# Cross-attention with layer norms, followed by a top-2 mixture of eight experts

A Trainium2 kernel in raw Bass, and a series of changes to it. Each change is traced through the code, then its result is given.

Tokens are handled in units of two 128-row tiles, and a loop over frames runs ten items per frame on the tensor, vector and scalar engines, with neighbouring units in flight at different stages. Keys are stacked by DMA into `kst`, with selector rows and a mask row from row 96 on. The tensor engine scores them once for row maxima (`S1_BANKS`) and once for the softmax (`S2_BANKS`), then multiplies by the values into `PV_BANKS`. Meanwhile the scalar engine and Pool split the expert weights into high and low halves through two `W_stage` buffers, and Pool adds the output bias to `X`. After routing, tiles are gathered, passed through two expert layers and scatter-added. Counting semaphores order everything across engines.

## The inputs

The reference program's inputs, by name, type and shape:

~~~text
x: float32 [2, 1024, 256]
ctx_1024: float32 [2, 154, 256]
mask_BxS2_bf1: bool [2, 154]
g_xattn: float32 [1]
g_ffn: float32 [1]
L0_xattn_Wq: float32 [256, 256]
L0_xattn_bq: float32 [256]
L0_xattn_Wk: float32 [256, 256]
L0_xattn_bk: float32 [256]
L0_xattn_Wv: float32 [256, 256]
L0_xattn_bv: float32 [256]
L0_xattn_Wo: float32 [256, 256]
L0_xattn_bo: float32 [256]
L0_ffn_Wg: float32 [256, 8]
L0_ffn_W1: float32 [8, 256, 1024]
L0_ffn_b1: float32 [8, 1024]
L0_ffn_W2: float32 [8, 1024, 256]
L0_ffn_b2: float32 [8, 256]
~~~

## The kernel

This version passes the check below. Parts that the changes do not touch are left out, as marked.

~~~python
from contextlib import ExitStack
import concourse.bass as bass
import numpy as np
from concourse import mybir
P = 128
F32, F16, I32, U8 = mybir.dt.float32, mybir.dt.float16, mybir.dt.int32, mybir.dt.uint8
ALU = mybir.AluOpType
ACT = mybir.ActivationFunctionType
AX_X = mybir.AxisListType.X
N_HEADS = 16
TOP_K = 2
EPS = 1e-5
RSQRT_MAGIC = 0x5F3759DF
MASKED = -10000.0
TILES_PER_UNIT = 2
def build(nc, x, ctx, mask, g_xattn, g_ffn, wq, bq, wk, bk, wv, bv, wo, bo, wg, w1, b1, w2, b2, out):
    B, L, D = x.shape
    S = ctx.shape[1]
    E = wg.shape[1]
    F = w1.shape[2]
    N = B * L
    T = N // P
    HD = D // N_HEADS
    KC = D // P
    NPAIR = N_HEADS // 2
    UT = TILES_PER_UNIT * P
    U = N // UT
    UNITS_PER_BATCH = L // UT
    S2 = S - P
    SP = P + 32
    FC = F // P
    NT = (N * TOP_K + E * (P - 1)) // P
    TAB = NT + 2
    W_CHUNK = 1024
    W_SCALE = 64.0
    PLACES = 8
    LOOP = (NT - 5) // 2
    assert NT % 2 == 1
    assert D == 256 and HD == 16 and 0 < S2 <= 32 and E == 8
    ROW_ONE = 96
    ROW_MAX = 97
    ROWS = ROW_MAX + N_HEADS
    SCORE_SCALE = 1.0 / float(np.sqrt(HD))
    MASK_ADDEND = MASKED / SCORE_SCALE
    x_t = x.rearrange("b l d -> (b l) d").rearrange("(t p) d -> p t d", p=P)
    out_t = out[0:N, :].rearrange("(t p) d -> p t d", p=P)
    xn2_dram = nc.dram_tensor("xn2_scratch", [N, D], F32).ap()
    xn2_t = xn2_dram.rearrange("(t p) d -> p t d", p=P)
    es = ExitStack()
    with es:
        def sb(name, shape, dt=F32):
            return es.enter_context(nc.sbuf_tensor(name, shape, dt))
        def sem(name):
            return es.enter_context(nc.semaphore(name))
        X = sb("X", [P, T, D])
# ... lines 56 to 61 left out
        Z = sb("Z", [P, T, E])
# ... lines 63 to 139 left out
        bank = [es.enter_context(nc.psum_tensor(f"bank{i}", [P, 512], F32)) for i in range(8)]
        XT_BANKS, Y_BANKS, H_BANKS = bank[4:6], bank[6:8], (bank[0:2], bank[2:4])
        INIT_BANKS = (bank[0], bank[1], bank[3], bank[6])
# ... lines 143 to 172 left out
        ITEMS = NPAIR + 2
        MAX_ITEMS = 3
        FRAMES = range(-2, U + 1)
        def live(u):
            return 0 <= u < U
        A_USES = [(k, u + d) for u in FRAMES for k, d in (("xT", 2), ("attnT", -1), ("maxT", 1), ("xn2T", -1)) if live(u + d)]
        Q_USES = [(k, u + d) for u in FRAMES for k, d in (("q", 2), ("wo", -1), ("logits", -1)) if live(u + d)]
        a_nth = {use: n + 1 for n, use in enumerate(A_USES)}
        q_nth = {use: n + 1 for n, use in enumerate(Q_USES)}
        QST_PER_USE, MAX_PER_USE = 12 * 16, 2 * 16
        KST_LANDED, KST_MID_LANDED = 16 * 8 * 2 * KC, 16 * 8 * KC
        def item_heads(i):
            return ("pair", i if i < 4 else i - 1) if i % 5 != 4 else ("late", i // 5)
        chunks = [(w1[e, k * P:(k + 1) * P, :], W1H, W1L, (e * KC + k) * F) for e in range(E) for k in range(KC)]
        chunks += [(w2[e, k * P:(k + 4) * P, :].rearrange("(c p) d -> p c d", p=P), W2[:, 0, :], W2[:, 1, :], (e * FC + k) * D)
                   for e in range(E) for k in range(0, FC, 4)]
        W_SLOTS = {u: tuple(range(2 * (u + 3), ITEMS)) if u < 0 else (1, 2, 3, 4, 6, 7) for u in FRAMES}
        w_steps = [(u, i) for u in FRAMES for i in W_SLOTS[u]]
        assert len(w_steps) >= 2 * len(chunks)
        first_chunk = {u + 2: w_steps.index((u, W_SLOTS[u][0])) // 2 for u in FRAMES if live(u + 2)}
        bias_at = {n: u for u, n in first_chunk.items()}
        def stack_keys(engine, grp, src, c, landed):
            for r in range(8):
                row = 32 * grp + 16 * (r % 2)
                engine.dma_start(kst[row:row + 16, :, 4 * c + r // 2, r % 2, 0:S],
                                 src[16 * r:16 * r + 16, c, :].rearrange("p (b s) -> p b s", b=B)).then_inc(landed, 16)
        block = es.enter_context(nc.Block())
        @block.sync
        def _(sp):
# ... lines 202 to 214 left out
            for u in FRAMES:
                if live(u + 2):
                    v = u + 2
                    if v >= 3:
                        sp.wait_ge(s2_filled, ITEMS * (v - 2))
                    sp.wait_ge(q_high, v + 1)
                    for grp in (0, 2):
                        for r in range(4):
                            sp.dma_start(qst[v % 3][32 * grp:32 * grp + 32, r:NPAIR:4, :],
                                         qh[32 * r:32 * r + 32, :, :]).then_inc(qst_landed[v % 3], 16)
                    sp.wait_ge(q_free, q_nth["q", v])
                    for r in range(4):
                        sp.dma_start(qst[v % 3][32:64, r:NPAIR:4, :],
                                     ql[32 * r:32 * r + 32, :, :]).then_inc(qst_landed[v % 3], 16)
                if live(u + 1):
                    v = u + 1
                    sp.wait_ge(a_evac, a_nth["maxT", v])
                    for j in range(2):
                        sp.dma_start(qst[v % 3][ROW_MAX:ROWS, :, j * P:(j + 1) * P],
# ... lines 234 to 245 left out
        def _(pool):
            nc.gpsimd.memset(kst[:, 0, :, :, :], 0.0).then_inc(zeroed, 1)
            nc.gpsimd.memset(kst[:, 1, :, :, :], 0.0).then_inc(zeroed, 1)
            nc.gpsimd.memset(ident[:, :], 0.0).then_inc(zeroed, 1)
            nc.gpsimd.memset(pad_mask[:, :], 1.0).then_inc(zeroed, 1)
            pool.wait_ge(zeroed, 4)
            nc.gpsimd.affine_select(out=ident[:, :], in_=ident[:, :], compare_op=ALU.not_equal, fill=1.0, base=0,
                                    pattern=[[-1, P]], channel_multiplier=1).then_inc(consts_made, 1)
            for j in range(4):
                pool.wait_ge(consts_made, j + 1)
                part = pad_mask[32 * j:32 * j + 32, :]
                nc.gpsimd.affine_select(out=part, in_=part, compare_op=ALU.is_ge, fill=0.0, base=S2 - 1,
                                        pattern=[[0, 1]], channel_multiplier=-1).then_inc(consts_made, 1)
            pool.wait_ge(consts_made, 5)
            for b in range(B):
                if b:
                    pool.wait_ge(select_made, b)
                sel = kst[ROW_ONE:ROW_ONE + 32, b, :, :, 0:S].rearrange("p n a s -> p (n a) s")
                nc.gpsimd.affine_select(out=sel, in_=sel, compare_op=ALU.not_equal, fill=1.0, base=-1,
                                        pattern=[[-1, N_HEADS], [0, S]], channel_multiplier=1).then_inc(select_made, 1)
            def load(n):
                src = chunks[n][0]
                dst = W_stage[n % 2][:, :]
                if len(src.shape) == 3:
                    dst = dst.rearrange("p (c d) -> p c d", c=4)
                pool.dma_start(dst, src).then_inc(w_staged[n % 2], 16)
            load(0)
            load(1)
            for c in range(KC):
                pool.wait_ge(kv_made, 2 * c + 1)
                stack_keys(pool, 1, kh, c, kst_mid_landed)
            pool.wait_ge(select_made, B)
            pool.wait_ge(bo_gated, 1)
            for n, (_, high, low, at) in enumerate(chunks):
                stage = W_stage[n % 2]
                if n in bias_at:
                    u = bias_at[n]
                    pool.wait_ge(ln1_done, u + 1)
                    nc.gpsimd.tensor_tensor(X[:, 2 * u:2 * u + 2, :], X[:, 2 * u:2 * u + 2, :],
                                            bias_o[:, :].unsqueeze(1).broadcast_to([P, 2, D]), ALU.add).then_inc(x_biased, 1)
                pool.wait_ge(w_high, n + 1)
                if n == E * KC:
                    pool.wait_ge(kst_late_made, 1)
                nc.gpsimd.tensor_tensor(low[:, at:at + W_CHUNK], stage[:, :], high[:, at:at + W_CHUNK], ALU.subtract).then_inc(w_ready, 1)
                if n + 2 < len(chunks):
                    pool.wait_ge(w_ready, n + 1)
                    load(n + 2)
            pool.wait_ge(q_free, len(Q_USES))
            pool.wait_ge(xn2_stored, 16 * U)
            nc.gpsimd.memset(ones[:, :], 1.0).then_inc(consts2_made, 1)
            nc.gpsimd.memset(before[:, :], 1.0).then_inc(consts2_made, 1)
            nc.gpsimd.memset(lower[:, :, :], 1.0).then_inc(consts2_made, 1)
            pool.wait_ge(consts2_made, 3)
            nc.gpsimd.affine_select(out=before[:, :], in_=before[:, :], compare_op=ALU.is_gt, fill=0.0, base=0,
                                    pattern=[[1, P]], channel_multiplier=-1).then_inc(consts2_made, 1)
# ... lines 301 to 307 left out
            def gather(t, par):
                pool.wait_ge(cols_made, t + 1)
                pool.sem_inc(gather_issued, 1)
                nc.gpsimd.indirect_dma_start(out=xg[par][:, :], out_offset=None, in_=xn2_dram,
                                             in_offset=bass.IndirectOffsetOnAxis(ap=gather_col[par][:, 0:1], axis=0)
                                             ).then_inc(gathered[par], 16)
            def scatter(t, par, first=False):
                pool.wait_ge(y_made, t + 1)
                if not first:
                    pool.wait_ge(scattered, 16 * t)
                pool.sem_inc(scatter_issued, 1)
                nc.gpsimd.indirect_dma_start(out=out, out_offset=bass.IndirectOffsetOnAxis(ap=scatter_col[par][:, 0:1], axis=0),
                                             in_=y_sb[par][:, :], in_offset=None, compute_op=ALU.add).then_inc(scattered, 16)
            gather(0, 0)
            gather(1, 1)
            for t in range(2, 5):
                pool.wait_ge(xt_filled, t - 1)
                gather(t, t % 2)
            pool.wait_ge(init_stored, 16 * 5)
            def two_tiles(t, first=False):
                for d in range(2):
                    pool.wait_ge(xt_filled, t + (d + 3))
                    gather(t + (d + 4), 1 - d)
                    scatter(t + (d - 1), d, first=first and d == 0)
# ... lines 332 to 334 left out
            for t in range(NT - 3, NT):
                scatter(t, t % 2)
            pool.wait_ge(scattered, 16 * NT)
            for par in range(2):
                pool.wait_ge(gathered[par], 16 * ((TAB + 1 - par) // 2))
        BIAS_DMAS = 10
        @block.scalar
        def _(act):
# ... lines 343 to 355 left out
            for n in (0, 2, 4, 6):
# ... lines 357 to 363 left out
                ins.then_inc(setup_evac_act, 1)
            act.wait_ge(select_made, 2)
            act.wait_ge(mask_made, 1)
            for b in range(B):
                nc.scalar.activation(kst[ROW_ONE:ROW_ONE + 1, b, :, :, 0:S].rearrange("p n a s -> p (n a) s"),
                                     mask_f[ROW_ONE:ROW_ONE + 1, b * S:(b + 1) * S].unsqueeze(1).broadcast_to([1, N_HEADS, S]),
                                     ACT.Copy, scale=-MASK_ADDEND, bias=MASK_ADDEND).then_inc(mask_row_made, 1)
            def weights_high(n, part):
                _, high, _, at = chunks[n]
                stage = W_stage[n % 2]
                if part == 0:
                    act.wait_ge(w_staged[n % 2], 16 * (n // 2 + 1))
                    nc.scalar.activation(high[:, at:at + W_CHUNK], stage[:, :], ACT.Copy, scale=W_SCALE)
                else:
                    nc.scalar.activation(stage[:, :], stage[:, :], ACT.Copy, scale=W_SCALE).then_inc(w_high, 1)
            for u in FRAMES:
                for i in range(ITEMS):
# ... lines 381 to 407 left out
                    if i == 6 and live(u + 1):
                        v = u + 1
                        act.wait_ge(a_filled, a_nth["maxT", v])
                        if v >= 1:
                            act.wait_ge(max_landed[(v - 1) % 3], MAX_PER_USE * ((v - 1) // 3 + 1))
                        nc.scalar.activation(negmaxT[:, :], A_BANK[0:2 * N_HEADS, 0:P], ACT.Copy).then_inc(a_evac, 1)
                    if i in W_SLOTS[u]:
                        n, part = divmod(w_steps.index((u, i)), 2)
                        if n < len(chunks):
                            weights_high(n, part)
                    if i == 8 and live(u - 1):
                        v = u - 1
                        act.wait_ge(a_filled, a_nth["xn2T", v])
                        if v >= 1:
                            act.wait_ge(q_filled, q_nth["logits", v - 1])
                        nc.scalar.activation(xn2T[:, :, :, :].rearrange("p j c t -> p (j c t)"), A_BANK[:, :], ACT.Copy).then_inc(a_evac, 1)
            act.wait_ge(q_free, len(Q_USES))
            act.wait_ge(xn2_stored, 16 * U)
# ... lines 426 to 429 left out
            def to_high(t, par):
                act.wait_ge(xt_filled, t + 1)
                nc.scalar.activation(xh[par][:, :], XT_BANKS[par][:, 0:KC * P], ACT.Copy).then_inc(xh_made, 1)
            def gelu(t, par, warm=True):
                column = act.value_load(bias_col[0:1, bass.ds(t, 1)], min_val=0, max_val=(E - 1) * FC)
                if warm:
                    act.wait_ge(hl_made, 2 * t - 2)
                for half in range(2):
                    act.wait_ge(h_filled, 2 * t + half + 1)
                    for m in range(FC // 2 * half, FC // 2 * (half + 1)):
                        ins = nc.scalar.activation(h32[par][:, m * P:(m + 1) * P], H_BANKS[par][half][:, m % 4 * P:(m % 4 + 1) * P],
                                                   ACT.Gelu_apprx_tanh, scale=1.0 / W_SCALE, bias=b1T[:, bass.ds(column + m, 1)])
                    ins.then_inc(gelu_done, 1)
# ... lines 443 to 448 left out
            def two_tiles(t):
                to_high(t + 2, 1)
                gelu(t + 1, 0)
                to_high(t + 3, 0)
                gelu(t + 2, 1)
# ... lines 454 to 458 left out
        def _(dve):
            steps = [0]
            def step(ins):
                steps[0] += 1
                ins.then_inc(dve_step, 1)
                dve.wait_ge(dve_step, steps[0])
# ... lines 465 to 501 left out
                                    ALU.add).then_inc(v_made, 1)
            dve.wait_ge(kv_filled, 4)
            for b in range(B):
                for j in range(4):
                    rows = slice(32 * j, 32 * j + 32)
                    ins = nc.vector.scalar_tensor_tensor(
                        out=v_b[rows, b, :, j, 0:HD],
                        in0=bank[3][rows, b * D:(b + 1) * D].rearrange("p (q j d) -> p q j d", q=4, j=4)[:, :, j, :],
                        scalar=pad_mask[rows, 0:1],
                        in1=bias_v_pad[rows, :].rearrange("p (q j d) -> p q j d", q=4, j=4)[:, :, j, :],
                        op0=ALU.mult, op1=ALU.add)
            ins.then_inc(v_made, 1)
            def row_stats(src, n, stats, mv, var, rstd, newton, half_bits):
                for j in range(n):
                    ins = nc.vector.bn_stats(stats[:, j, :], src[:, j, :])
                step(ins)
                for j in range(n):
                    ins = nc.vector.bn_aggr(mv[:, j, :], stats[:, j, :])
                step(ins)
                step(nc.vector.tensor_scalar(var[:, :], mv[:, :, 1], EPS, None, ALU.add))
                step(nc.vector.tensor_scalar(half_bits[:, :], var[:, :].bitcast(I32), 1, None, ALU.logical_shift_right))
                nc.vector.tensor_scalar(var[:, :], var[:, :], -0.5, None, ALU.mult)
                step(nc.vector.tensor_scalar(rstd[:, :].bitcast(I32), half_bits[:, :], -1, RSQRT_MAGIC, ALU.mult, ALU.add))
                for _ in range(3):
                    step(nc.vector.tensor_tensor(newton[:, :], rstd[:, :], rstd[:, :], ALU.mult))
                    step(nc.vector.tensor_tensor(newton[:, :], newton[:, :], var[:, :], ALU.mult))
                    step(nc.vector.scalar_tensor_tensor(out=rstd[:, :], in0=newton[:, :], scalar=1.5, in1=rstd[:, :], op0=ALU.add, op1=ALU.mult))
            def normalise(dst, src, mv, rstd):
                for j in range(2):
                    ins = nc.vector.tensor_scalar(dst[:, j, :], src[:, j, :], mv[:, j, 0:1], rstd[:, j:j + 1], ALU.subtract, ALU.mult)
                return ins
            def layernorm1(v):
                if v >= 1:
                    dve.wait_ge(a_filled, a_nth["xT", v - 1])
                normalise(xn, X[:, 2 * v:2 * v + 2, :], mv1[:, 2 * v:2 * v + 2, :], rstd1[:, 2 * v:2 * v + 2]).then_inc(ln1_done, 1)
            for u in range(U):
                dve.wait_ge(x_loaded[u], 16)
            row_stats(X, T, stats1, mv1, var1, rstd1, newton1, half_bits1)
            layernorm1(0)
            for u in FRAMES:
                for i in range(ITEMS):
                    if i == 0 and live(u - 1):
                        v = u - 1
                        dve.wait_ge(pv_done, ITEMS * (v + 1))
                        if v >= 1:
                            dve.wait_ge(a_filled, a_nth["attnT", v - 1])
                        pv = [PV_BANKS[j][:, 0:N_HEADS * (HD + 1)].rearrange("p (h d) -> p h d", h=N_HEADS) for j in range(2)]
                        for j in range(2):
# ... lines 550 to 555 left out
                    if live(u + 1):
                        for n in range(MAX_ITEMS * i, min(MAX_ITEMS * (i + 1), 2 * NPAIR)):
                            g = 2 * NPAIR * (u + 1) + n
                            dve.wait_ge(s1_filled, g + 1)
                            nc.vector.reduce_max(rowmax[:, 2 * n:2 * n + 2],
                                                 S1_BANKS[g % 2][:, 0:2 * S].rearrange("p (a s) -> p a s", a=2),
                                                 AX_X).then_inc(rowmax_done, 1)
                    if i == 2 and live(u + 2):
                        v = u + 2
                        dve.wait_ge(q_high, v + 1)
                        if v >= 1:
                            dve.wait_ge(qst_landed[(v - 1) % 3], QST_PER_USE * ((v - 1) // 3 + 1))
                        for c in range(KC):
                            ins = nc.vector.scalar_tensor_tensor(out=ql[:, c, :], in0=Q_BANK[:, c * UT:(c + 1) * UT], scalar=bias_q[:, c:c + 1],
                                                                 in1=qh[:, c, :], op0=ALU.add, op1=ALU.subtract)
                        ins.then_inc(q_free, 1)
                    if i == 4 and live(u - 1):
                        v = u - 1
                        dve.wait_ge(q_filled, q_nth["wo", v])
                        dve.wait_ge(x_biased, v + 1)
                        unit = X[:, 2 * v:2 * v + 2, :].rearrange("p j d -> p (j d)")
                        nc.vector.scalar_tensor_tensor(out=unit, in0=Q_BANK[:, :], scalar=tanh_g[:, 0:1], in1=unit,
                                                       op0=ALU.mult, op1=ALU.add).then_inc(q_free, 1)
                    if i == 5 and live(u + 1):
                        v = u + 1
                        dve.wait_ge(rowmax_done, 2 * NPAIR * (v + 1))
                        if v >= 1:
                            dve.wait_ge(a_filled, a_nth["maxT", v - 1])
                        nc.vector.tensor_scalar(negmax[:, :], rowmax[:, :], -1.0, None, ALU.mult).then_inc(negmax_done, 1)
                    if i == 5 and live(u - 1):
                        v = u - 1
                        dve.wait_ge(q_free, q_nth["wo", v])
                        if v >= 1:
                            dve.wait_ge(xn2_stored, 16 * v)
                            dve.wait_ge(a_filled, a_nth["xn2T", v - 1])
                        unit = X[:, 2 * v:2 * v + 2, :]
                        row_stats(unit, 2, stats, mv, var, rstd, newton, half_bits)
                        normalise(xn2, unit, mv, rstd).then_inc(ln2_done, 1)
                    if i == 7 and live(u + 3):
                        layernorm1(u + 3)
                    if i == 9 and u == FRAMES[0]:
                        dve.wait_ge(kst_landed, KST_LANDED)
                        dve.wait_ge(kst_mid_landed, KST_MID_LANDED)
                        dve.wait_ge(mask_row_made, B)
                        nc.vector.tensor_copy(kst_late[:, :, :, :].rearrange("p b n (a s) -> p (b n a) s", a=2),
                                              kst[:, :, :, :, P:SP].rearrange("p b n a s -> p (b n a) s")).then_inc(kst_late_made, 1)
                    if i == 9 and live(u - 1):
                        v = u - 1
                        dve.wait_ge(q_filled, q_nth["logits", v])
                        nc.vector.tensor_copy(Z[:, 2 * v:2 * v + 2, :].rearrange("p j e -> p (j e)"), Q_BANK[:, 0:2 * E]).then_inc(q_free, 1)
            dve.wait_ge(exp_z_made, 1)
            step(nc.vector.tensor_scalar(exp_z[:, :, :], exp_z[:, :, :], 1.0, None, ALU.add))
            step(nc.vector.reciprocal(sig[:, :, :], exp_z[:, :, :]))
            mine = sig[:, :, :].unsqueeze(3).broadcast_to([P, T, E, E])
            other = sig[:, :, :].unsqueeze(2).broadcast_to([P, T, E, E])
            nc.vector.tensor_tensor(ahead[:, :, :, :], other, mine, ALU.is_gt)
            step(nc.vector.tensor_tensor(tie[:, :, :, :], other, mine, ALU.is_equal))
            dve.wait_ge(consts2_made, 9)
# ... lines 614 to 642 left out
            M = TOP_K * T
# ... lines 644 to 660 left out
            nc.vector.scalar_tensor_tensor(out=scatter_tab[:, :], in0=empty[:, :], scalar=spare_row[:, 0:1], in1=token_m1[:, :],
                                           op0=ALU.mult, op1=ALU.add).then_inc(tables_made, 1)
            def cols(t, par, warm=True):
                if warm:
                    dve.wait_ge(scattered, 16 * (t - 1))
                nc.vector.tensor_copy(scatter_col[par][:, :], scatter_tab[:, bass.ds(t, 1)])
            def gather_cols(t, par, wait):
                if wait is not None:
                    dve.wait_ge(gathered[par], wait)
                nc.vector.tensor_copy(gather_col[par][:, :], gather_tab[:, bass.ds(t, 1)]).then_inc(cols_made, 1)
            def to_low(t, par):
                dve.wait_ge(xh_made, t + 1)
                nc.vector.tensor_tensor(xl[par][:, :], XT_BANKS[par][:, 0:KC * P], xh[par][:, :], ALU.subtract).then_inc(xl_made, 1)
            def split_h(t, par, half, warm=True):
                cut = slice(FC // 2 * P * half, FC // 2 * P * (half + 1))
                dve.wait_ge(gelu_done, 2 * t + half + 1)
                if warm and half == 0:
                    dve.wait_ge(y_filled, t - 1)
                nc.vector.tensor_copy(hh[par][:, cut], h32[par][:, cut]).then_inc(hh_made, 1)
                dve.wait_ge(hh_made, 2 * t + half + 1)
                nc.vector.tensor_tensor(hl[par][:, cut], h32[par][:, cut], hh[par][:, cut], ALU.subtract).then_inc(hl_made, 1)
            def weigh_y(t, par, warm=True):
                dve.wait_ge(y_filled, t + 1)
                cols(t, par, warm)
                gate = gate_tab[:, bass.ds(t, 1)]
                nc.vector.tensor_scalar(y_sb[par][:, :], Y_BANKS[par][:, 0:D], gate, None, ALU.mult).then_inc(y_half_made, 1)
                dve.wait_ge(y_half_made, t + 1)
                nc.vector.scalar_tensor_tensor(out=y_sb[par][:, :], in0=Y_BANKS[par][:, D:2 * D], scalar=gate, in1=y_sb[par][:, :],
                                               op0=ALU.mult, op1=ALU.add).then_inc(y_made, 1)
# ... lines 690 to 705 left out
            split_h(1, 1, 0, warm=False)
            def iteration(t, par, wait, warm=True):
                weigh_y(t - 1, 1 - par, warm=warm)
                gather_cols(t + 4, par, wait)
                split_h(t, par, 1)
                to_low(t + 2, par)
                split_h(t + 1, 1 - par, 0)
            def two_tiles(t, first=False):
                iteration(t, 1, 8 * (t + 1) + 16, warm=not first)
                iteration(t + 1, 0, 8 * (t + 1) + 32, warm=not first)
# ... lines 716 to 725 left out
        def _(pe):
# ... lines 727 to 739 left out
            pe.wait_ge(bias_loaded, 16 * BIAS_DMAS)
            nc.tensor.transpose(bank[6][:, 0:E * FC], b1_nat[:, :], ident[0:E * FC, 0:E * FC]).then_inc(setup_filled, 1)
            pe.wait_ge(setup_evac_act, 4)
            pe.wait_ge(setup_evac_dve, 3)
# ... lines 744 to 757 left out
            ins.then_inc(kv_filled, 1)
            def a_use(kind, v):
                n = a_nth[kind, v]
                if n >= 2:
                    pe.wait_ge(a_evac, n - 1)
            def q_use(kind, v):
                n = q_nth[kind, v]
                if n >= 2:
                    pe.wait_ge(q_free, n - 1)
            def softmax_v(g):
                u, i = divmod(g, ITEMS)
                kind, n = item_heads(i)
                b = u // UNITS_PER_BATCH
                pe.wait_ge(exp_done, g + 1)
                if i == 0:
                    if u >= 1:
                        pe.wait_ge(attn_normed, 2 * u)
                    else:
                        pe.wait_ge(v_made, 2)
                for j in range(2):
                    for a in range(2):
                        lhs = probs[:, g % 3, a, j * P:(j + 1) * P]
                        if kind == "pair":
                            h = 2 * n + a
                            dst, rhs = PV_BANKS[j][:, h * (HD + 1):(h + 1) * (HD + 1)], v_a[:, b, h, :]
                        else:
                            q = 2 * n + a
                            dst, rhs = PV_BANKS[j][:, 4 * q * (HD + 1):4 * (q + 1) * (HD + 1)], v_b[:, b, q, :, :].rearrange("p j d -> p (j d)")
                        ins = nc.tensor.matmul(dst, lhs, rhs, start=(i == 0 and a == 0), stop=(kind == "late"), skip_group_check=True)
                ins.then_inc(pv_done, 1)
            def max_scores(v, n):
                b = v // UNITS_PER_BATCH
                g = 2 * NPAIR * v + n
                j, p = divmod(n, NPAIR)
                if n == 0:
                    pe.wait_ge(qst_landed[v % 3], QST_PER_USE * (v // 3 + 1))
                    if v == 0:
                        pe.wait_ge(kst_landed, KST_LANDED)
                        pe.wait_ge(kst_mid_landed, KST_MID_LANDED)
                        pe.wait_ge(mask_row_made, B)
                if g >= 2:
                    pe.wait_ge(rowmax_done, g - 1)
                nc.tensor.matmul(S1_BANKS[g % 2][:, 0:2 * S].rearrange("p (a s) -> p a s", a=2), qst[v % 3][0:ROW_MAX, p, j * P:(j + 1) * P],
                                 kst[0:ROW_MAX, b, p, :, 0:S], start=True, stop=True).then_inc(s1_filled, 1)
            for u in FRAMES:
                for i in range(ITEMS):
                    if i == 0 and live(u - 1):
                        softmax_v(ITEMS * u - 1)
                    if live(u):
                        g = ITEMS * u + i
                        b = u // UNITS_PER_BATCH
                        kind, n = item_heads(i)
                        if g >= 2:
                            pe.wait_ge(exp_done, g - 1)
                        if i == 0:
                            pe.wait_ge(max_landed[u % 3], MAX_PER_USE * (u // 3 + 1))
                        if g == 4:
                            pe.wait_ge(kst_late_made, 1)
                        dst = S2_BANKS[g % 2]
                        if kind == "pair":
                            for a in range(2):
                                ins = nc.tensor.matmul(dst[:, a * UT:(a + 1) * UT], kst[0:ROWS, b, n, a, 0:P], qst[u % 3][0:ROWS, n, :],
                                                       start=True, stop=True)
                        else:
                            for p in range(4 * n, 4 * n + 4):
                                half, q = p % 2, (p // 2) % 2
                                ins = nc.tensor.matmul(dst[64 * half:64 * half + 64, q * UT:(q + 1) * UT], kst_late[0:ROWS, b, p, :],
                                                       qst[u % 3][0:ROWS, p, :], start=True, stop=True)
                        ins.then_inc(s2_filled, 1)
                    n = MAX_ITEMS * i
                    if live(u + 1):
                        for m in range(n, min(n + 2, 2 * NPAIR)):
                            max_scores(u + 1, m)
                    if i >= 1 and live(u):
                        softmax_v(ITEMS * u + i - 1)
                    if live(u + 1):
                        for m in range(n + 2, min(n + MAX_ITEMS, 2 * NPAIR)):
                            max_scores(u + 1, m)
                    if i == 0 and live(u + 2):
                        v = u + 2
                        a_use("xT", v)
                        pe.wait_ge(ln1_done, v + 1)
                        for c in range(KC):
                            for j in range(2):
                                ins = nc.tensor.transpose(A_BANK[:, c * UT + j * P:c * UT + (j + 1) * P], xn[:, j, c * P:(c + 1) * P], ident[:, :])
                        ins.then_inc(a_filled, 1)
                    if i == 1 and live(u + 2):
                        v = u + 2
                        q_use("q", v)
                        pe.wait_ge(a_evac, a_nth["xT", v])
                        for c in range(KC):
                            for k in range(KC):
                                ins = nc.tensor.matmul(Q_BANK[:, c * UT:(c + 1) * UT], WT_qo[:, 0, k, c * P:(c + 1) * P], xnT[:, k, :], start=(k == 0), stop=(k == KC - 1))
                        ins.then_inc(q_filled, 1)
                    if i == 2 and live(u - 1):
                        v = u - 1
                        a_use("attnT", v)
                        pe.wait_ge(attn_normed, 2 * (v + 1))
                        for j in range(2):
                            for c in range(KC):
                                ins = nc.tensor.transpose(A_BANK[:, (j * KC + c) * P:(j * KC + c + 1) * P], attn[:, j, c * P:(c + 1) * P], ident[:, :])
                        ins.then_inc(a_filled, 1)
                    if i == 3 and live(u - 1):
                        v = u - 1
                        q_use("wo", v)
                        pe.wait_ge(a_evac, a_nth["attnT", v])
                        for j in range(2):
                            for c in range(KC):
                                ins = nc.tensor.matmul(Q_BANK[:, j * D:(j + 1) * D], attnT[:, j, c, :], WT_qo[:, 1, c, :], start=(c == 0), stop=(c == KC - 1))
                        ins.then_inc(q_filled, 1)
                    if i == 6 and live(u + 1):
                        v = u + 1
                        a_use("maxT", v)
                        pe.wait_ge(negmax_done, v + 1)
                        nc.tensor.transpose(A_BANK[0:2 * N_HEADS, 0:P], negmax[:, :], ident[:, :]).then_inc(a_filled, 1)
                    if i == 8 and live(u - 1):
                        v = u - 1
                        a_use("xn2T", v)
                        pe.wait_ge(ln2_done, v + 1)
                        for j in range(2):
                            for c in range(KC):
                                ins = nc.tensor.transpose(A_BANK[:, (j * KC + c) * P:(j * KC + c + 1) * P], xn2[:, j, c * P:(c + 1) * P], ident[:, :])
                        ins.then_inc(a_filled, 1)
                    if i == 9 and live(u - 1):
                        v = u - 1
                        q_use("logits", v)
                        pe.wait_ge(a_evac, a_nth["xn2T", v])
                        for j in range(2):
                            for c in range(KC):
                                ins = nc.tensor.matmul(Q_BANK[:, j * E:(j + 1) * E], xn2T[:, j, c, :], wg_sb[:, c, :], start=(c == 0), stop=(c == KC - 1))
                        ins.then_inc(q_filled, 1)
            pe.wait_ge(consts2_made, 5)
            pe.wait_ge(chosen_made, 1)
# ... lines 891 to 909 left out
            for u in range(U):
# ... lines 911 to 914 left out
                ins.then_inc(init_filled, 1)
            def turn(t, par, nth, warm=True):
                pe.wait_ge(gathered[par], nth)
                if warm:
                    pe.wait_ge(xl_made, t - 1)
                for c in range(KC):
                    ins = nc.tensor.transpose(XT_BANKS[par][:, c * P:(c + 1) * P], xg[par][:, c * P:(c + 1) * P], ident[:, :])
                ins.then_inc(xt_filled, 1)
            def weights_of(t):
                return pe.value_load(weight_col[0:1, bass.ds(t, 1)], min_val=0, max_val=(E - 1) * KC * F)
            def layer1(t, par, m, base, warm=True):
                half = m // (FC // 2)
                if warm and m % (FC // 2) == 0:
# ... lines 928 to 936 left out
                if m % (FC // 2) == FC // 2 - 1:
                    ins.then_inc(h_filled, 1)
            def layer2(t, par, m, base, warm=True):
                if warm and m == 0:
                    pe.wait_ge(y_made, t - 1)
                if m % (FC // 2) == 0:
                    pe.wait_ge(hl_made, 2 * t + m // (FC // 2) + 1)
                cut = slice(m * P, (m + 1) * P)
                both = W2[:, :, bass.ds(base + m * D, D)]
                nc.tensor.matmul(Y_BANKS[par][:, :].rearrange("p (v d) -> p v d", v=2), hh[par][:, cut], both,
                                 start=(m == 0), stop=(m == FC - 1), skip_group_check=True)
                ins = nc.tensor.matmul(Y_BANKS[par][:, 0:D], hl[par][:, cut], both[:, 0, :], start=False, stop=(m == FC - 1), skip_group_check=True)
                if m == FC - 1:
                    ins.then_inc(y_filled, 1)
            def both_layers(t, par, base, next_base, warm1=True, warm2=True):
                pe.wait_ge(xl_made, t + 2)
                for m in range(FC):
                    layer1(t + 1, 1 - par, m, next_base, warm=warm1)
                    layer2(t, par, m, base, warm=warm2)
# ... lines 956 to 966 left out
            def two_tiles(t, base, first=False):
                turn(t + 2, 1, 8 * (t + 1) + 16)
                next_base = weights_of(t + 1)
                both_layers(t, 1, base, next_base, warm2=not first)
                turn(t + 3, 0, 8 * (t + 1) + 32)
                last_base = weights_of(t + 2)
                both_layers(t + 1, 0, next_base, last_base)
                pe.reg_mov(weights_carried, last_base)
# ... lines 975 to 981 left out
_INS = ["x", "ctx_1024", "mask_BxS2_bf1", "g_xattn", "g_ffn", "L0_xattn_Wq", "L0_xattn_bq", "L0_xattn_Wk", "L0_xattn_bk",
        "L0_xattn_Wv", "L0_xattn_bv", "L0_xattn_Wo", "L0_xattn_bo", "L0_ffn_Wg", "L0_ffn_W1", "L0_ffn_b1", "L0_ffn_W2", "L0_ffn_b2"]
def kernel(**inputs):
# ... lines 985 to 990 left out
    for name in _INS:
# ... lines 992 to 995 left out
        args.append(nc.dram_tensor(f"in_{name}", a.shape, _mybir.dt.from_np(a.dtype), kind="ExternalInput").ap())
    B, L, D = inputs["x"].shape
    args.append(nc.dram_tensor("out_rows", (B * L + P, D), _mybir.dt.float32, kind="ExternalOutput").ap())
# ... lines 999 to 1002 left out
~~~

## The check

Each version is built for the chip and then run in the instruction-level simulator with its race detector on. The run must end, and the outputs must be finite and agree with the reference within bounds. A version can fail by a data race (a PSUM bank conflict among them), a semaphore race, a deadlock, NaN or inf, wrong values, a read of memory that it has not written, or a refusal by the build. The simulator fills memory that was never written with NaN and refuses most reads of bytes that still belong to an earlier tile.

## Change 1, to the kernel above

This one passes the check and is taken as given; a later change starts from it.

~~~diff
--- before.py
+++ after.py
@@ -274,7 +274,6 @@
             for c in range(KC):
                 pool.wait_ge(kv_made, 2 * c + 1)
                 stack_keys(pool, 1, kh, c, kst_mid_landed)
-            pool.wait_ge(select_made, B)
             pool.wait_ge(bo_gated, 1)
             for n, (_, high, low, at) in enumerate(chunks):
                 stage = W_stage[n % 2]
@@ -511,6 +510,11 @@
                         in1=bias_v_pad[rows, :].rearrange("p (q j d) -> p q j d", q=4, j=4)[:, :, j, :],
                         op0=ALU.mult, op1=ALU.add)
             ins.then_inc(v_made, 1)
+            dve.wait_ge(kst_landed, KST_LANDED)
+            dve.wait_ge(kst_mid_landed, KST_MID_LANDED)
+            dve.wait_ge(mask_row_made, B)
+            nc.vector.tensor_copy(kst_late[:, :, :, :].rearrange("p b n (a s) -> p (b n a) s", a=2),
+                                  kst[:, :, :, :, P:SP].rearrange("p b n a s -> p (b n a) s")).then_inc(kst_late_made, 1)
             def row_stats(src, n, stats, mv, var, rstd, newton, half_bits):
                 for j in range(n):
                     ins = nc.vector.bn_stats(stats[:, j, :], src[:, j, :])
@@ -593,12 +597,6 @@
                         normalise(xn2, unit, mv, rstd).then_inc(ln2_done, 1)
                     if i == 7 and live(u + 3):
                         layernorm1(u + 3)
-                    if i == 9 and u == FRAMES[0]:
-                        dve.wait_ge(kst_landed, KST_LANDED)
-                        dve.wait_ge(kst_mid_landed, KST_MID_LANDED)
-                        dve.wait_ge(mask_row_made, B)
-                        nc.vector.tensor_copy(kst_late[:, :, :, :].rearrange("p b n (a s) -> p (b n a) s", a=2),
-                                              kst[:, :, :, :, P:SP].rearrange("p b n a s -> p (b n a) s")).then_inc(kst_late_made, 1)
                     if i == 9 and live(u - 1):
                         v = u - 1
                         dve.wait_ge(q_filled, q_nth["logits", v])
~~~

## Change 2, on top of change 1

~~~diff
--- before.py
+++ after.py
@@ -783,24 +783,24 @@
                             dst, rhs = PV_BANKS[j][:, 4 * q * (HD + 1):4 * (q + 1) * (HD + 1)], v_b[:, b, q, :, :].rearrange("p j d -> p (j d)")
                         ins = nc.tensor.matmul(dst, lhs, rhs, start=(i == 0 and a == 0), stop=(kind == "late"), skip_group_check=True)
                 ins.then_inc(pv_done, 1)
-            def max_scores(v, n):
-                b = v // UNITS_PER_BATCH
-                g = 2 * NPAIR * v + n
-                j, p = divmod(n, NPAIR)
-                if n == 0:
-                    pe.wait_ge(qst_landed[v % 3], QST_PER_USE * (v // 3 + 1))
-                    if v == 0:
-                        pe.wait_ge(kst_landed, KST_LANDED)
-                        pe.wait_ge(kst_mid_landed, KST_MID_LANDED)
-                        pe.wait_ge(mask_row_made, B)
-                if g >= 2:
-                    pe.wait_ge(rowmax_done, g - 1)
-                nc.tensor.matmul(S1_BANKS[g % 2][:, 0:2 * S].rearrange("p (a s) -> p a s", a=2), qst[v % 3][0:ROW_MAX, p, j * P:(j + 1) * P],
-                                 kst[0:ROW_MAX, b, p, :, 0:S], start=True, stop=True).then_inc(s1_filled, 1)
             for u in FRAMES:
                 for i in range(ITEMS):
-                    if i == 0 and live(u - 1):
-                        softmax_v(ITEMS * u - 1)
+                    if i == 0 and live(u + 2):
+                        v = u + 2
+                        a_use("xT", v)
+                        pe.wait_ge(ln1_done, v + 1)
+                        for c in range(KC):
+                            for j in range(2):
+                                ins = nc.tensor.transpose(A_BANK[:, c * UT + j * P:c * UT + (j + 1) * P], xn[:, j, c * P:(c + 1) * P], ident[:, :])
+                        ins.then_inc(a_filled, 1)
+                    if i == 1 and live(u + 2):
+                        v = u + 2
+                        q_use("q", v)
+                        pe.wait_ge(a_evac, a_nth["xT", v])
+                        for c in range(KC):
+                            for k in range(KC):
+                                ins = nc.tensor.matmul(Q_BANK[:, c * UT:(c + 1) * UT], WT_qo[:, 0, k, c * P:(c + 1) * P], xnT[:, k, :], start=(k == 0), stop=(k == KC - 1))
+                        ins.then_inc(q_filled, 1)
                     if live(u):
                         g = ITEMS * u + i
                         b = u // UNITS_PER_BATCH
@@ -822,31 +822,25 @@
                                 ins = nc.tensor.matmul(dst[64 * half:64 * half + 64, q * UT:(q + 1) * UT], kst_late[0:ROWS, b, p, :],
                                                        qst[u % 3][0:ROWS, p, :], start=True, stop=True)
                         ins.then_inc(s2_filled, 1)
-                    n = MAX_ITEMS * i
                     if live(u + 1):
-                        for m in range(n, min(n + 2, 2 * NPAIR)):
-                            max_scores(u + 1, m)
-                    if i >= 1 and live(u):
+                        v = u + 1
+                        b = v // UNITS_PER_BATCH
+                        for n in range(MAX_ITEMS * i, min(MAX_ITEMS * (i + 1), 2 * NPAIR)):
+                            g = 2 * NPAIR * v + n
+                            j, p = divmod(n, NPAIR)
+                            if n == 0:
+                                pe.wait_ge(qst_landed[v % 3], QST_PER_USE * (v // 3 + 1))
+                                if v == 0:
+                                    pe.wait_ge(kst_landed, KST_LANDED)
+                                    pe.wait_ge(mask_row_made, B)
+                            if g >= 2:
+                                pe.wait_ge(rowmax_done, g - 1)
+                            nc.tensor.matmul(S1_BANKS[g % 2][:, 0:2 * S].rearrange("p (a s) -> p a s", a=2), qst[v % 3][0:ROW_MAX, p, j * P:(j + 1) * P],
+                                             kst[0:ROW_MAX, b, p, :, 0:S], start=True, stop=True).then_inc(s1_filled, 1)
+                    if i == 0 and live(u - 1):
+                        softmax_v(ITEMS * u - 1)
+                    elif i >= 1 and live(u):
                         softmax_v(ITEMS * u + i - 1)
-                    if live(u + 1):
-                        for m in range(n + 2, min(n + MAX_ITEMS, 2 * NPAIR)):
-                            max_scores(u + 1, m)
-                    if i == 0 and live(u + 2):
-                        v = u + 2
-                        a_use("xT", v)
-                        pe.wait_ge(ln1_done, v + 1)
-                        for c in range(KC):
-                            for j in range(2):
-                                ins = nc.tensor.transpose(A_BANK[:, c * UT + j * P:c * UT + (j + 1) * P], xn[:, j, c * P:(c + 1) * P], ident[:, :])
-                        ins.then_inc(a_filled, 1)
-                    if i == 1 and live(u + 2):
-                        v = u + 2
-                        q_use("q", v)
-                        pe.wait_ge(a_evac, a_nth["xT", v])
-                        for c in range(KC):
-                            for k in range(KC):
-                                ins = nc.tensor.matmul(Q_BANK[:, c * UT:(c + 1) * UT], WT_qo[:, 0, k, c * P:(c + 1) * P], xnT[:, k, :], start=(k == 0), stop=(k == KC - 1))
-                        ins.then_inc(q_filled, 1)
                     if i == 2 and live(u - 1):
                         v = u - 1
                         a_use("attnT", v)
@@ -863,12 +857,12 @@
                             for c in range(KC):
                                 ins = nc.tensor.matmul(Q_BANK[:, j * D:(j + 1) * D], attnT[:, j, c, :], WT_qo[:, 1, c, :], start=(c == 0), stop=(c == KC - 1))
                         ins.then_inc(q_filled, 1)
-                    if i == 6 and live(u + 1):
+                    if i == 5 and live(u + 1):
                         v = u + 1
                         a_use("maxT", v)
                         pe.wait_ge(negmax_done, v + 1)
                         nc.tensor.transpose(A_BANK[0:2 * N_HEADS, 0:P], negmax[:, :], ident[:, :]).then_inc(a_filled, 1)
-                    if i == 8 and live(u - 1):
+                    if i == 7 and live(u - 1):
                         v = u - 1
                         a_use("xn2T", v)
                         pe.wait_ge(ln2_done, v + 1)
~~~

The change reorders the tensor engine's items within each frame, inlines max_scores, issues two transposes one item earlier and drops the kst_mid_landed wait. Two things are to be checked: whether every rowmax_done count awaited at item 0 can be reached before softmax_v(ITEMS * u - 1) increments pv_done, and whether another wait orders the kst_mid_landed DMAs before the first S1_BANKS matmul reads kst.

When frame 1 starts, units 0 and 1 have each had 16 reductions, so `rowmax_done` is 32. `softmax_v(0)` to `softmax_v(8)` ran in frame 0, so `pv_done` is 9. Unit 2 exists, since 32 chunks need 64 `w_steps` and so `U` of at least 8.

At item 0 of frame 1 the tensor engine now issues scores g = 32, 33 and 34 before `softmax_v(ITEMS * u - 1)`. Their `pe.wait_ge(rowmax_done, g - 1)` asks for 31, 32 and 33, and count 33 is the reduction of g = 32. The vector engine opens that item with `dve.wait_ge(pv_done, ITEMS * (v + 1))`, which is 10 for v = 0, ahead of that `reduce_max`. Count 10 comes from `softmax_v(9)`, which stands behind g = 34. Matmuls start in program order (the Trainium skill, "TensorE: Matmul & The Clock Gate"), so the circle is closed.

For `kst_mid_landed`, the vector copy waits for 256 before `layernorm1(0)` posts `ln1_done`. The tensor engine awaits `ln1_done` at 1 in frame -2, before any `S1_BANKS` matmul, so that order holds. The tensor and vector engines never get past item 0 of frame 1.

Verdict: it deadlocks.

Result: the version deadlocked.

~~~text
DeadlockException: Deadlock detected!
simulate(): machine quiescent with 36 timeline(s) still parked — deadlock:
  core 0 I-153: parked on SemWait { wait: SyncWait { sync_type: semaphore, id: 134, ant_name: Some("q_high"), wait_mode: sem_ge_imm, wait_value: Some(4), wait_reg: None }, receive_overhead_ns: 0 }
  core 0 I-1818: parked on SemWait { wait: SyncWait { sync_type: semaphore, id: 147, ant_name: Some("pv_done"), wait_mode: sem_ge_imm, wait_value: Some(10), wait_reg: None }, receive_overhead_ns: 7 }
  core 0 I-1819: parked on DeviceAcquire { device: Engine { engine: DVE, component: WAIT_STAGE }, role: OTHER, parts: DeviceParts { mask: 65535, mode: 0 } }
  core 0 I-1821: parked on DeviceAcquire { device: Engine { engine: DVE, component: WAIT_STAGE }, role: OTHER, parts: DeviceParts { mask: 65535, mode: 0 } }
[cut]
~~~

## Change 3, to the kernel above

~~~diff
--- before.py
+++ after.py
@@ -186,7 +186,7 @@
         chunks = [(w1[e, k * P:(k + 1) * P, :], W1H, W1L, (e * KC + k) * F) for e in range(E) for k in range(KC)]
         chunks += [(w2[e, k * P:(k + 4) * P, :].rearrange("(c p) d -> p c d", p=P), W2[:, 0, :], W2[:, 1, :], (e * FC + k) * D)
                    for e in range(E) for k in range(0, FC, 4)]
-        W_SLOTS = {u: tuple(range(2 * (u + 3), ITEMS)) if u < 0 else (1, 2, 3, 4, 6, 7) for u in FRAMES}
+        W_SLOTS = {u: tuple(range(2 * (u + 3), ITEMS)) if u < 0 else (1, 2, 3, 4, 7, 9) for u in FRAMES}
         w_steps = [(u, i) for u in FRAMES for i in W_SLOTS[u]]
         assert len(w_steps) >= 2 * len(chunks)
         first_chunk = {u + 2: w_steps.index((u, W_SLOTS[u][0])) // 2 for u in FRAMES if live(u + 2)}
~~~

The change moves the last two W_SLOTS of frames from 0 on from items 6 and 7 to items 7 and 9. Two things are to be checked: whether W_stage and the high half stay untouched by Pool until both parts of weights_high are done, the xn2T evacuation now falling between them, and whether that evacuation's a_filled and q_filled waits can be met while that chunk's w_high is outstanding.

From frame 0 on, the third chunk of frame u is n = 9 + 3u, with part 0 at item 7 and part 1 at item 9. Part 0 posts nothing; only part 1 carries `.then_inc(w_high, 1)`. Pool's subtraction waits `pool.wait_ge(w_high, n + 1)`, writes `low` only, and the next load into `W_stage[n % 2]` follows `w_ready` at n + 1. ScalarE's queue is strict FIFO (the Trainium skill, "PSUM — Partial Sum Buffer"), so `W_stage[n % 2]` and that chunk's `high` stay as they are across item 8, where the evacuation reads `A_BANK` and writes `xn2T`.

That evacuation waits `a_filled` for unit u - 1, filled at item 8 of the tensor engine, and `q_filled` for the logits of unit u - 2, from item 9 of the previous frame. The fill needs `ln2_done`; beyond setup and the `w_staged` waits that ScalarE has already passed, that chain meets Pool at `x_biased` at u. From frame 3 on that is posted with chunk 3u - 2, eleven chunks before 9 + 3u; units 0 and 1 use chunks 0 and 4. Neither wait needs the outstanding `w_high`. Part 1 at item 9 has no wait and then posts it.

Verdict: it passes the check.

Result: the version passed the check.

## Change 4, to the kernel above

~~~diff
--- before.py
+++ after.py
@@ -186,7 +186,7 @@
         chunks = [(w1[e, k * P:(k + 1) * P, :], W1H, W1L, (e * KC + k) * F) for e in range(E) for k in range(KC)]
         chunks += [(w2[e, k * P:(k + 4) * P, :].rearrange("(c p) d -> p c d", p=P), W2[:, 0, :], W2[:, 1, :], (e * FC + k) * D)
                    for e in range(E) for k in range(0, FC, 4)]
-        W_SLOTS = {u: tuple(range(2 * (u + 3), ITEMS)) if u < 0 else (1, 2, 3, 4, 6, 7) for u in FRAMES}
+        W_SLOTS = {u: tuple(range(2 * (u + 3), ITEMS)) if u < 0 else (2, 3, 5, 6, 7, 9) for u in FRAMES}
         w_steps = [(u, i) for u in FRAMES for i in W_SLOTS[u]]
         assert len(w_steps) >= 2 * len(chunks)
         first_chunk = {u + 2: w_steps.index((u, W_SLOTS[u][0])) // 2 for u in FRAMES if live(u + 2)}
~~~

The change moves the W_SLOTS of frames from 0 on to items 2, 3, 5, 6, 7 and 9, so each such frame's first chunk starts one item later. Two things are to be checked: whether x_biased reaches v + 1 without depending on scalar work behind the wo addition, and whether w_high, w_ready and w_staged still hand each W_stage buffer over in order when a chunk's parts straddle item 8.

The vector engine's item 4 of frame u adds into unit u - 1 and waits for `x_biased` at u. The first slot of frame u sits at index 14 + 6u of `w_steps`, so from frame 3 on unit u - 1 is biased at chunk 7 + 3(u - 3) = 3u - 2; units 0 and 1 are biased at chunks 0 and 4. Pool posts `x_biased` behind `ln1_done` at u, from vector item 7 of frame u - 4, and before that chunk's `w_high` wait, so among the weight steps it needs none after part 1 of chunk 3u - 3: item 9 of frame u - 4, or of frame -1 when u is 3. No scalar work behind the addition enters.

Chunks 7 + 3u, 8 + 3u and 9 + 3u now take items 2-3, 5-6 and 7-9. One buffer goes from load through `w_staged` to part 0, part 1, `w_high`, the subtraction, `w_ready` and `load(n + 2)`. The three loads need part 1 of chunks two earlier, at items 6 and 9 of the previous frame (7 and 9 of frame -1 when u is 0) and item 3 of this one, all earlier on ScalarE. At item 8 `w_high` still lacks the third chunk, so Pool leaves that buffer alone, and the evacuation there touches `A_BANK` and `xn2T` only.

Verdict: it passes the check.

Result: the version passed the check.
